# A change to a kernel

A Trainium2 kernel in raw Bass for eight cores. Each change is traced through the code before it is run; then its result is given, and at the end why.

## The inputs

From the reference program:

~~~python
kernel_name = 'mk_adaln_d1_jaxref_2048_c56ccb'
def setup_inputs(seed: int = 0):
    np.random.seed(seed)
    _w = jnp.asarray
    def _L0_attn_setup():
        import jax, jax.numpy as jnp
        import numpy as np
        HIDDEN = 2048
        N_HEADS = 16
        N_KV = 8
        HEAD_DIM = HIDDEN // N_HEADS
        GROUPS = N_HEADS // N_KV
        N_LAYERS = 28
        key = jax.random.key(seed)
        k0, k1, k2, k3, k4 = jax.random.split(key, 5)
        std = HIDDEN ** (-0.5)
        o_std = (2 * N_LAYERS) ** (-0.5)
        hidden_states = jax.random.normal(k0, (1, 2048, HIDDEN), dtype=jnp.float32)
        wq = jax.random.normal(k1, (N_HEADS * HEAD_DIM, HIDDEN), dtype=jnp.float32) * std
        wk = jax.random.normal(k2, (N_KV * HEAD_DIM, HIDDEN), dtype=jnp.float32) * std
        wv = jax.random.normal(k3, (N_KV * HEAD_DIM, HIDDEN), dtype=jnp.float32) * std
        wo = jax.random.normal(k4, (HIDDEN, HIDDEN), dtype=jnp.float32) * o_std
        return {'hidden_states': hidden_states, 'wq': wq, 'wk': wk, 'wv': wv, 'wo': wo}
    _L0_attn_in = _L0_attn_setup()
    def _L0_ffn_setup():
        import jax, jax.numpy as jnp
        import numpy as np
        TOP_K = 2
        EPS = 1e-06
        key = jax.random.key(seed)
        ks = jax.random.split(key, 5)
        B, S, D, E = (4, 2048, 2048, 8)
        sd = 1.0 / np.sqrt(D)
        return {'x': jax.random.normal(ks[0], (B, S, D), jnp.float32), 'router_w': jax.random.normal(ks[1], (D, E), jnp.float32) * sd, 'router_b': jnp.zeros((E,), jnp.float32), 'expert_w': jax.random.normal(ks[2], (E, D, D), jnp.float32) * sd, 'expert_b': jnp.zeros((E, D), jnp.float32), 'proj_w': jax.random.normal(ks[3], (D, D), jnp.float32) * sd, 'proj_b': jnp.zeros((D,), jnp.float32), 'norm_w': jnp.ones((D,), jnp.float32)}
    _L0_ffn_in = _L0_ffn_setup()
    _L0_c = _w((lambda *s: np.random.randn(*s).astype(np.float32) * 0.05)(2, 2048))
    _L0_wmod = _w((lambda *s: np.random.randn(*s).astype(np.float32) * 0.05)(2048, 6 * 2048) * (2048 ** -0.5))
    _d = {
        "L0_attn_hidden_states": _L0_attn_in["hidden_states"],
        "L0_attn_wq": _L0_attn_in["wq"],
        "L0_attn_wk": _L0_attn_in["wk"],
        "L0_attn_wv": _L0_attn_in["wv"],
        "L0_attn_wo": _L0_attn_in["wo"],
        "L0_ffn_router_w": _L0_ffn_in["router_w"],
        "L0_ffn_router_b": _L0_ffn_in["router_b"],
        "L0_ffn_expert_w": _L0_ffn_in["expert_w"],
        "L0_ffn_expert_b": _L0_ffn_in["expert_b"],
        "L0_ffn_proj_w": _L0_ffn_in["proj_w"],
        "L0_ffn_proj_b": _L0_ffn_in["proj_b"],
        "L0_ffn_norm_w": _L0_ffn_in["norm_w"],
        "L0_c": _L0_c,
        "L0_wmod": _L0_wmod,
    }
    _x0 = _d["L0_attn_hidden_states"]
    _d["L0_attn_hidden_states"] = jax.random.normal(jax.random.fold_in(jax.random.key(seed), 1), (2, 4096, 2048), dtype=_x0.dtype)
    del _x0
    return _d
~~~

## The kernel

This version passes the check below. Parts that the changes do not touch are left out, as marked.

~~~python
import numpy as np
from contextlib import ExitStack
import concourse.bass as bass
import concourse.mybir as mybir
from concourse.bass_utils import run_bass_kernel_spmd
F32 = mybir.dt.float32
BF16 = mybir.dt.bfloat16
U8 = mybir.dt.uint8
I32 = mybir.dt.int32
U32 = mybir.dt.uint32
AF = mybir.ActivationFunctionType
ALU = mybir.AluOpType
AX = mybir.AxisListType.X
D = 2048
DC = 16
S = 4096
T = 1024
NG = 8
E = 8
KB = 1024
NEG_BIG = -1e30
NTC = S // 128
NB = S // 512
VW = 132
NIT = 32
STEPS = 16
MODS = (2, 3, 4, 5)
CSUM_IT = (9, 13, 17, 25)
NOV = 15
NBK = E + NOV
EC = 256
NCH = D // EC
RING = 11
NSTG = 6
NEO = 4
def _place(nc, backing, name, shape, dtype, off):
    per_part = int(np.prod(shape[1:])) * mybir.dt.size(dtype)
    limit = int(np.prod(backing.shape[1:])) * mybir.dt.size(backing.dtype)
    assert off + per_part <= limit, (name, off, per_part, limit)
    base = nc.lookup_mloc(backing).addr
    return nc.alloc_sbuf_tensor_at(name, list(shape), dtype, offset=base + off)
def build_program():
    nc = bass.Bass("TRN2", target_bir_lowering=False)
    xb = nc.dram_tensor("xb", [S, D], F32, kind="ExternalInput")
    wq_h = nc.dram_tensor("wq_h", [16, 128, DC, 128], F32, kind="ExternalInput")
    wk_t = nc.dram_tensor("wk_t", [D, 1024], F32, kind="ExternalInput")
    wv_t = nc.dram_tensor("wv_t", [D, 1024], F32, kind="ExternalInput")
    wo_h = nc.dram_tensor("wo_h", [128, DC, D], F32, kind="ExternalInput")
    router_w = nc.dram_tensor("router_w", [D, E], F32, kind="ExternalInput")
    router_b = nc.dram_tensor("router_b", [1, E], F32, kind="ExternalInput")
    expert_w = nc.dram_tensor("expert_w", [NCH, E, 128, DC, EC], F32, kind="ExternalInput")
    expert_b = nc.dram_tensor("expert_b", [E, D], F32, kind="ExternalInput")
    proj_w = nc.dram_tensor("proj_w", [128, DC, D], F32, kind="ExternalInput")
    proj_b = nc.dram_tensor("proj_b", [1, D], F32, kind="ExternalInput")
    norm_w = nc.dram_tensor("norm_w", [1, D], F32, kind="ExternalInput")
    cvec = nc.dram_tensor("cvec", [1, D], F32, kind="ExternalInput")
    wmod = nc.dram_tensor("wmod", [D, 6 * D], F32, kind="ExternalInput")
    yout = nc.dram_tensor("yout", [T, D], F32, kind="ExternalOutput")
    ks = nc.dram_tensor("ks", [NG, 128, S], BF16, kind="Internal")
    vs = nc.dram_tensor("vs", [NG, 128, NTC, VW], BF16, kind="Internal")
    x2s = nc.dram_tensor("x2s", [T, D], F32, kind="Internal")
    rows = nc.dram_tensor("rows", [2, D], F32, kind="Internal")
    xs = nc.dram_tensor("xs", [E * T, D], BF16, kind="Internal")
    h2s = nc.dram_tensor("h2s", [8, 128, DC * 128], BF16, kind="Internal")
    eo = nc.dram_tensor("eo", [NBK * 128, D], BF16, kind="Internal")
    arena = nc.alloc_sbuf_tensor("arena", [128, 201 * KB], U8)
    def at(name, shape, dtype, off):
        return _place(nc, arena, name, shape, dtype, off)
# ... lines 69 to 74 left out
    vst = at("vst", [128, 2, 4, 4, VW], BF16, 168 * KB)
# ... lines 76 to 89 left out
    before = at("before", [128, 128], BF16, 81 * KB)
# ... lines 91 to 103 left out
    xt = at("xt", [128, NBK, DC, 128], BF16, 0)
    ebc = at("ebc", [16, D], BF16, 92 * KB)
    ebf = at("ebf", [16, D], F32, 96 * KB)
    eos = at("eos", [128, NEO, EC], BF16, 96 * KB)
    wr = at("wr", [128, RING * DC * EC], BF16, 104 * KB)
    stg = at("stg", [128, NSTG, D], BF16, 168 * KB)
    ebh = at("ebh", [16, D], BF16, 193 * KB)
    ebl = at("ebl", [16, D], BF16, 0)
    slf = at("slf", [1, 2, NCH, NOV], F32, 8 * KB)
    big = at("big", [128, 2, 16, E], F32, 199 * KB)
    sli = at("sli", [1, NCH, NOV], I32, 200 * KB)
    oneh = at("oneh", [16, NBK, 128], BF16, 193 * KB)
    pws = [at("pw0", [128, 8, D], BF16, 0), at("pw1", [128, 4, D], BF16, 176 * KB),
           at("pw2", [128, 4, D], BF16, 104 * KB)]
    gb = at("gb", [128, 2, 2, D], BF16, 32 * KB)
    ct = at("ct", [128, 2, D], BF16, 48 * KB)
    cfr = at("cfr", [128, 2, DC, 128], BF16, 56 * KB)
    x2r = at("x2r", [128, 2, D], F32, 64 * KB)
    cpr = at("cpr", [128, D], F32, 80 * KB)
    h2r = at("h2r", [128, 2, DC, 128], BF16, 120 * KB)
    yt = at("yt", [128, 3, D], F32, 128 * KB)
    pb_b = at("pb_b", [128, D], F32, 152 * KB)
    s3_b = at("s3_b", [128, D], F32, 160 * KB)
    junk = at("junk", [128, 5, 512], BF16, 168 * KB)
    ident = nc.alloc_sbuf_tensor("ident", [128, 128], BF16)
    identf = nc.alloc_sbuf_tensor("identf", [128, 128], F32)
    ones_row = nc.alloc_sbuf_tensor("ones_row", [1, 128], F32)
    ones_col_bf = nc.alloc_sbuf_tensor("ones_col_bf", [128, 1], BF16)
    ones_col = nc.alloc_sbuf_tensor("ones_col", [128, 1], F32)
    ones8 = nc.alloc_sbuf_tensor("ones8", [8, 128], F32)
    dg8 = nc.alloc_sbuf_tensor("dg8", [8, 8], F32)
    km8 = nc.alloc_sbuf_tensor("km8", [8, 1], F32)
    kmx = nc.alloc_sbuf_tensor("kmx", [128, NG], F32)
    kmb = nc.alloc_sbuf_tensor("kmb", [128, NG], F32)
    qmx = nc.alloc_sbuf_tensor("qmx", [128, 8], F32)
    qg1 = nc.alloc_sbuf_tensor("qg1", [128, 1], F32)
    bt = nc.alloc_sbuf_tensor("bt", [128, 4], F32)
    sff = nc.alloc_sbuf_tensor("sff", [128, DC], F32)
    modfm = nc.alloc_sbuf_tensor("modfm", [128, 6, DC], F32)
    gsc = nc.alloc_sbuf_tensor("gsc", [128, DC], F32)
    gsc2 = nc.alloc_sbuf_tensor("gsc2", [128, DC], F32)
    bno = nc.alloc_sbuf_tensor("bno", [128, 2, 24], F32)
    bna = nc.alloc_sbuf_tensor("bna", [128, 2, 2], F32)
    st1 = nc.alloc_sbuf_tensor("st1", [128, 2, 2], F32)
    sc = nc.alloc_sbuf_tensor("sc", [1, 16], F32)
    nwfm = nc.alloc_sbuf_tensor("nwfm", [128, DC], F32)
    rcp = nc.alloc_sbuf_tensor("rcp", [128, 8], F32)
    rb_b = nc.alloc_sbuf_tensor("rb_b", [128, 8, E], F32)
    ridx = nc.alloc_sbuf_tensor("ridx", [128, 8, E], F32)
    sfm = nc.alloc_sbuf_tensor("sfm", [128, DC], BF16)
    cfm = nc.alloc_sbuf_tensor("cfm", [128, DC], F32)
    rwb = nc.alloc_sbuf_tensor("rwb", [128, DC, E], BF16)
    logits = nc.alloc_sbuf_tensor("logits", [128, 2, E], F32)
    lsc = nc.alloc_sbuf_tensor("lsc", [128, E], F32)
    lmx = nc.alloc_sbuf_tensor("lmx", [128, 1], F32)
    msc = nc.alloc_sbuf_tensor("msc", [128, 6, 8], F32)
    oh = nc.alloc_sbuf_tensor("oh", [128, 8, 2, E], F32)
    mkb = nc.alloc_sbuf_tensor("mkb", [128, 8, E], BF16)
    cumb = nc.alloc_sbuf_tensor("cumb", [128, 8, E], BF16)
    ecol = nc.alloc_sbuf_tensor("ecol", [128, E], F32)
    pcol = nc.alloc_sbuf_tensor("pcol", [128, 1], F32)
    pm = nc.alloc_sbuf_tensor("pm", [16, 4], F32)
    posx = nc.alloc_sbuf_tensor("posx", [128, 3, E], F32)
    posf = nc.alloc_sbuf_tensor("posf", [128, 8, 2], F32)
    posi = nc.alloc_sbuf_tensor("posi", [128, 8, 2], U32)
    cnt = nc.alloc_sbuf_tensor("cnt", [128, 4, E], F32)
    jv = nc.alloc_sbuf_tensor("jv", [128, 4, NOV], F32)
    gidx = nc.alloc_sbuf_tensor("gidx", [128, NOV], U32)
    pv = nc.alloc_sbuf_tensor("pv", [128, 4, 16], F32)
    eri = nc.alloc_sbuf_tensor("eri", [128, 16], U32)
    s3fm = nc.alloc_sbuf_tensor("s3fm", [128, DC], F32)
    ssq = nc.alloc_sbuf_tensor("ssq", [128, 8, 4], F32)
    rrms = nc.alloc_sbuf_tensor("rrms", [128, 8, 3], F32)
    bias_g = nc.alloc_sbuf_tensor("bias_g", [128, 2], F32)
    consts = nc.alloc_sbuf_tensor("consts", [128, 8], F32)
    P = [nc.alloc_psum_tensor(f"p{i}", [128, 512], F32) for i in range(4)]
    PS = nc.alloc_psum_tensor("ps4", [128, 4, 512], F32)
    def wo_at(jc, i):
        return wos[jc // 8][:, jc % 8, i * 512:(i + 1) * 512]
    def pw_at(dc, i):
        p, c = (0, dc) if dc < 8 else (dc // 4 - 1, dc % 4)
        return pws[p][:, c, i * 512:(i + 1) * 512]
    def u_tile(tc):
        return u_rings[tc % 4 // 2][:, tc % 2, :]
    def w_slot(n, e):
        return (n * E + e) % RING
    def last_bank(t, i):
        return PS[:, i, :] if t % 2 == 0 else P[i][:, :]
    with ExitStack() as stack:
        def sem(name):
            return stack.enter_context(nc.semaphore(name))
        s_init = sem("s_init")
# ... lines 196 to 205 left out
        s_ha = sem("s_ha")
        s_hv = sem("s_hv")
        s_hm = sem("s_hm")
        s_ones = sem("s_ones")
        s_wk = sem("s_wk")
        s_wv = sem("s_wv")
        s_kg = sem("s_kg")
# ... lines 213 to 260 left out
        s_row = sem("s_row")
        s_gab = sem("s_gab")
        s_pn = sem("s_pn")
        s_ridx = sem("s_ridx")
        s_rw = sem("s_rw")
        s_rb = sem("s_rb")
        s_lg = sem("s_lg")
        s_con = sem("s_con")
# ... lines 269 to 276 left out
        s_gi = sem("s_gi")
# ... lines 278 to 283 left out
        s_gq = sem("s_gq")
        s_xa = sem("s_xa")
        s_xv = sem("s_xv")
        s_we = [sem(f"s_we{i}") for i in range(RING)]
        s_em = sem("s_em")
        s_si = sem("s_si")
        s_eo = [sem(f"s_eo{i}") for i in range(NEO)]
# ... lines 291 to 308 left out
        def _(sp):
# ... lines 310 to 369 left out
            def spill_h2(tc):
                sp.wait_ge(s_h2, 4 * (tc + 1))
                sp.dma_start(out=bass.AP(h2s, tc * 128 * D, [[D, 128], [128, DC], [1, 128]]),
                             in_=h2[:, :, tc * 128:(tc + 1) * 128]).then_inc(s_hs, 16)
# ... lines 374 to 386 left out
                sp.wait_ge(s_xs[i], 64)
            for r in range(2):
                sp.dma_start(out=ebf[8 * r:8 * r + 8, :], in_=expert_b[:, :]).then_inc(s_ebl, 16)
            for k in range(NCH * NBK):
                n, b = k // NBK, k % NBK
                sp.wait_ge(s_si, k + 1)
                sp.dma_start(out=bass.AP(eo, b * 128 * D + n * EC, [[D, 128], [1, EC]]),
                             in_=eos[:, k % NEO, :]).then_inc(s_eo[k % NEO], 16)
            for tc in range(2):
                sp.dma_start(out=h2r[:, tc, :, :],
                             in_=bass.AP(h2s, tc * 128 * D, [[D, 128], [1, D]])).then_inc(s_h2r[tc], 16)
            sp.dma_start(out=pb_b[:, :], in_=bass.AP(proj_b, 0, [[0, 128], [1, D]])).then_inc(s_pn, 16)
            sp.dma_start(out=s3_b[:, :], in_=bass.AP(rows, D, [[0, 128], [1, D]])).then_inc(s_pn, 16)
            for tc in range(8):
                if tc >= 2:
# ... lines 402 to 408 left out
        def _(g):
# ... lines 410 to 415 left out
            g.memset(ones_row[:, :], 1.0).then_inc(s_init, 1)
            g.memset(ones_col[:, :], 1.0).then_inc(s_init, 1)
            g.memset(ones8[:, :], 1.0).then_inc(s_init, 1)
            g.memset(ones_col_bf[:, :], 1.0).then_inc(s_init, 1)
            g.memset(consts[:, 0:1], 1e-5).then_inc(s_init, 1)
            g.memset(consts[:, 1:2], 1e-6).then_inc(s_init, 1)
            g.memset(consts[:, 2:3], 1.0 / float(D)).then_inc(s_init, 1)
            g.memset(consts[:, 3:4], float(1.0 / np.sqrt(128.0))).then_inc(s_init, 1)
            g.memset(consts[:, 4:5], 1.0 / 128.0).then_inc(s_init, 1)
            g.memset(vst[:, :, :, :, 128:VW], 1.0).then_inc(s_ones, 1)
            for e in range(E):
                g.memset(ridx[:, :, e:e + 1], float(E - e)).then_inc(s_ridx, 1)
            g.dma_start(out=rwb[:, :, :], in_=bass.AP(router_w, 0, [[8, 128], [1024, DC], [1, 8]]),
                        allow_slow_non_contiguous=True).then_inc(s_rw, 16)
            for n in range(32):
                if n >= 4:
# ... lines 432 to 464 left out
            def load_head(hd):
                if hd >= 3:
                    g.wait_ge(s_qm, 2 * (hd - 3) + 2)
                g.dma_start(out=wq[:, hd % 3, :, :],
                            in_=bass.AP(wq_h, hd * 128 * 2048, [[2048, 128], [1, 2048]])).then_inc(s_wq[hd % 3], 16)
# ... lines 470 to 477 left out
                            in_=bass.AP(wo_h, i * 2 * D, [[DC * D, 128], [1, 2 * D]])).then_inc(s_wo, 16)
            def load_weights(w):
                s = w % RING
                if w >= RING:
                    g.wait_ge(s_em, NBK * ((w - RING) // E + 1))
                elif w == 0:
                    g.wait_ge(s_x2, 32)
                elif w == 8:
                    g.wait_ge(s_gq, 4 * NBK)
                g.dma_start(out=wr[:, s * DC * EC:(s + 1) * DC * EC],
                            in_=bass.AP(expert_w, w * 128 * DC * EC,
                                        [[DC * EC, 128], [1, DC * EC]])).then_inc(s_we[s], 16)
            def load_first(b):
                if b >= NSTG:
                    g.wait_ge(s_gq, 4 * (b - NSTG + 1))
                g.dma_start(out=stg[:, b % NSTG, :],
                            in_=bass.AP(xs, b * T * D, [[D, 128], [1, D]])).then_inc(s_gl[b % NSTG], 16)
            def load_further(j):
                b = E + j
                g.wait_ge(s_gq, 4 * (b - NSTG + 1))
                g.indirect_dma_start(out=stg[:, b % NSTG, :], out_offset=None, in_=xs[:, :],
                                     in_offset=bass.IndirectOffsetOnAxis(ap=gidx[:, j:j + 1], axis=0),
                                     ).then_inc(s_gl[b % NSTG], 16)
            g.wait_ge(s_z, 128)
            for tc in range(8):
# ... lines 503 to 505 left out
                                         out_offset=bass.IndirectOffsetOnAxis(ap=posi[:, tc, i:i + 1], axis=0),
                                         in_=u_tile(tc), in_offset=None).then_inc(s_sc[tc % 4], 16)
                if tc == 6:
                    load_weights(0)
                    load_weights(1)
            g.wait_ge(s_lg, 8)
            g.wait_ge(s_hs, 128)
            for i in range(4):
                g.wait_ge(s_sc[i], 64)
            for b in range(NSTG):
                load_first(b)
            load_weights(2)
            for b in range(NSTG, E):
                load_first(b)
            load_weights(3)
            g.wait_ge(s_gi, 1)
            for w in range(4, 8):
                load_weights(w)
                for j in range(4 * (w - 4), min(NOV, 4 * (w - 3))):
                    load_further(j)
            for w in range(8, NCH * E):
                load_weights(w)
            def load_proj(i):
                p, c = (0, 2 * i) if i < 4 else (i // 2 - 1, i % 2 * 2)
                g.dma_start(out=pws[p][:, c:c + 2, :],
                            in_=bass.AP(proj_w, i * 2 * D, [[DC * D, 128], [1, 2 * D]])).then_inc(s_pw, 16)
            def load_outputs(tc):
                if tc >= 2:
                    g.wait_ge(s_ct, tc - 1)
                for i in range(2):
                    g.indirect_dma_start(out=gb[:, tc % 2, i, :], out_offset=None, in_=eo[:, :],
                                         in_offset=bass.IndirectOffsetOnAxis(
                                             ap=eri[:, 2 * tc + i:2 * tc + i + 1], axis=0),
                                         ).then_inc(s_gb[tc % 2], 16)
            g.wait_ge(s_em, NBK * (NCH - 1))
            for i in range(4, 7):
                load_proj(i)
            g.wait_ge(s_em, NBK * (NCH - 1) + E)
            for i in range(4):
                load_proj(i)
            g.wait_ge(s_em, NBK * NCH)
            g.wait_ge(s_er, 1)
            for i in range(NEO):
                g.wait_ge(s_eo[i], 16 * (NCH * NBK // NEO))
            load_outputs(0)
            load_proj(7)
            for tc in range(1, 8):
                load_outputs(tc)
        @block.tensor
        def _(pe):
            def four_transposes(out, src, c0, done):
                for j in range(4):
                    ins = pe.matmul(out[:, j * 128:(j + 1) * 128], src(c0 + j), ident[:, :],
                                    start=True, stop=True)
                ins.then_inc(done, 1)
# ... lines 561 to 570 left out
            def k_norms(n):
                pe.wait_ge(s_ksq, n + 1)
                b, gg = n // 8, n % 8
                for i in range(4):
                    ins = pe.matmul(P[3][:, gg * 32 + b * 4 + i:gg * 32 + b * 4 + i + 1],
                                    ksq[:, n % 4, i * 128:(i + 1) * 128], ones_col_bf[:, 0:1],
                                    start=True, stop=True)
                ins.then_inc(s_kn, 1)
# ... lines 579 to 589 left out
            def q_norms(m):
                pe.wait_ge(s_qsq, m + 1)
                for i in range(4):
                    ins = pe.matmul(P[2][:, i:i + 1], qsq[:, i * 128:(i + 1) * 128], ones_col_bf[:, 0:1],
                                    start=True, stop=True)
                ins.then_inc(s_qn, 1)
            def bias_row(gg):
                pe.wait_ge(s_qg, gg + 1)
                pe.matmul(P[3][0:1, 0:128], qg1[:, 0:1], identf[:, :], start=True, stop=True).then_inc(s_b1, 1)
            def bias_col(gg):
                pe.wait_ge(s_b2, gg + 1)
                pe.matmul(P[3][:, 0:1], ones_row[0:1, :], sc[0:1, 0:1], start=True, stop=True).then_inc(s_b3, 1)
            def scores(u):
                n, kp = u // STEPS, u % STEPS
                gg = n // 4
                for i in range(2):
                    kc = 2 * kp + i
                    ins = pe.matmul(PS[:, u % 2 * 2 + i, :], kgs[gg % 2][:, kc * 128:(kc + 1) * 128],
                                    qu[:, n % 8, :], start=True, stop=True)
                ins.then_inc(s_st, 1)
# ... lines 610 to 620 left out
            def attn_transposes(n):
                pe.wait_ge(s_atm, n + 1)
                four_transposes(P[3], lambda qs: atm[:, qs, :], 0, s_at)
            def column_sums(v, lo, hi):
                if lo == 0:
                    pe.wait_ge(s_acc, DC * (v + 1))
                for c in range(lo, hi):
                    ins = pe.matmul(P[3][:, c:c + 1], acc[:, v % 2, c * 128:(c + 1) * 128], ones_col[:, 0:1],
                                    start=True, stop=True)
                if hi == DC:
                    ins.then_inc(s_cs, 1)
            def turn_group(n, grp):
                if grp == 0:
                    pe.wait_ge(s_u2, n + 1)
                q = 4 * n + grp
                if q >= 2:
                    pe.wait_ge(s_h2, q - 1)
                four_transposes(P[q % 2], lambda c: u_tile(n)[:, c * 128:(c + 1) * 128],
                                grp * 4, s_tp2)
            def route_tile(n):
                pe.wait_ge(s_h2, 4 * (n + 1))
                if n > 0:
                    pe.wait_ge(s_mk, n)
                for dc in range(DC):
                    ins = pe.matmul(P[2][:, 8 * n:8 * n + 8], h2[:, dc, n * 128:(n + 1) * 128], rwb[:, dc, :],
                                    start=(dc == 0), stop=(dc == DC - 1))
                ins.then_inc(s_lg, 1)
# ... lines 648 to 656 left out
            def turn_block(b):
                pe.wait_ge(s_gl[b % NSTG], 16 * (b // NSTG + 1))
                for grp in range(4):
                    q = 4 * b + grp
                    if q >= 4:
                        pe.wait_ge(s_xa if q % 2 == 0 else s_xv, (q - 4) // 2 + 1)
                    elif q == 2:
                        pe.wait_ge(s_gi, 1)
                    four_transposes(P[q % 4], lambda c: stg[:, b % NSTG, c * 128:(c + 1) * 128], 4 * grp, s_gq)
            def block_out(n, b, weights):
                k = NBK * n + b
                if k >= 4:
                    pe.wait_ge(s_si, k - 3)
                if n == 0:
                    pe.wait_ge(s_xa, 2 * (b + 1))
                    pe.wait_ge(s_xv, 2 * (b + 1))
                bank = PS[:, k % 4, 0:EC]
                for dc in range(DC):
                    pe.matmul(bank, xt[:, b, dc, :], weights(dc), start=(dc == 0), stop=False)
                if k == 0:
                    pe.wait_ge(s_eb, 1)
                pe.matmul(bank, oneh[:, b, :], ebc[:, n * EC:(n + 1) * EC], start=False, stop=True).then_inc(s_em, 1)
            def first_block(n, e):
                s = w_slot(n, e)
                pe.wait_ge(s_we[s], 16 * ((n * E + e) // RING + 1))
                block_out(n, e, lambda dc: wr[:, (s * DC + dc) * EC:(s * DC + dc + 1) * EC])
            def further_block(n, j, offset):
                v = pe.snap(offset, donate=False, min_val=0, max_val=(RING - 1) * DC * EC)
                cache = pe.get_value_cache()
                k = NBK * n + E + j
                pe.wait_ge(s_si, k - 3)
                if n == 0:
                    pe.wait_ge(s_xa, 2 * (E + j + 1))
                    pe.wait_ge(s_xv, 2 * (E + j + 1))
                bank = PS[:, k % 4, 0:EC]
                for dc in range(DC):
                    place = v + dc * EC
                    ap = wr[:, bass.ds(place, EC)]
                    pe.matmul(bank, xt[:, E + j, dc, :], ap, start=(dc == 0), stop=False)
                    low = pe.lower_ap(ap)
                    for value in ((place, place * 2) if dc else (place * 2,)):
                        pe.free_register(cache.lookup(value).val)
                    pe.free_register(type(offset)(low.regref, offset.engine))
                pe.free_register(v.val)
                pe.matmul(bank, oneh[:, E + j, :], ebc[:, n * EC:(n + 1) * EC],
                          start=False, stop=True).then_inc(s_em, 1)
            pe.wait_ge(s_init, 11)
            pe.wait_ge(s_silu, 1)
            for n in range(32):
                pe.wait_ge(s_wm[n % 4], 16 * (n // 4 + 1))
# ... lines 707 to 815 left out
            pe.wait_ge(s_wo, 128)
            pe.wait_ge(s_qnr, NIT)
            pe.wait_ge(s_rw, 16)
            pe.wait_ge(s_con, 63)
            pe.matmul(P[3][:, 136:137], before[:, :], ones_col_bf[:, 0:1], start=True, stop=True).then_inc(s_pc, 1)
            for tc in range(8):
                for i in range(4):
# ... lines 823 to 844 left out
            pe.wait_ge(s_pos, 8)
            pe.matmul(P[3][:, 128:136], ones_bf[:, :], cumb[:, 7, :], start=True, stop=True).then_inc(s_rk, 1)
            for e in range(E):
                turn_block(e)
            offs = [pe.alloc_register(f"off{j}") for j in range(NOV)]
            for n in range(NCH):
                for e in range(E):
                    first_block(n, e)
                    if n == 0:
                        for j in range(2 * e, min(NOV, 2 * e + 2)):
                            turn_block(E + j)
                if n == 0:
                    pe.wait_ge(s_gi, 2)
                pe.reg_load(offs, sli[0:1, n, :])
                for j in range(NOV):
                    further_block(n, j, offs[j])
            def turn_sum(tc, i):
                if i == 0:
                    pe.wait_ge(s_ct, tc + 1)
                if tc >= 2:
                    pe.wait_ge(s_ty, 4 * (tc - 2) + i + 1)
                four_transposes(last_bank(tc, i), lambda c: ct[:, tc % 2, c * 128:(c + 1) * 128], 4 * i, s_ctp)
            pe.wait_ge(s_si, NCH * NBK)
            for i in range(4):
                turn_sum(0, i)
# ... lines 870 to 884 left out
        def _(v):
            own = [0]
            def then(ins):
                own[0] += 1
                ins.then_inc(s_v, 1)
                v.wait_ge(s_v, own[0])
            def first_stats(tc):
                sl = tc % 2
                v.wait_ge(s_x[tc % 3], 16 * (tc // 3 + 1))
                for q4 in range(4):
                    ins = v.bn_stats(bno[:, sl, q4 * 6:(q4 + 1) * 6], xin[:, tc % 3, q4 * 512:(q4 + 1) * 512])
                then(ins)
                v.bn_aggr(bna[:, sl, :], bno[:, sl, :]).then_inc(s_va1, 1)
# ... lines 898 to 905 left out
            def first_norm_block(b):
                first_stats(4 * b)
                for tc in range(4 * b, 4 * b + 4):
                    if tc % 4 < 3:
                        first_stats(tc + 1)
                    first_norm(tc)
            def gate(vi):
                then(v.tensor_scalar(gsc[:, :], modfm[:, vi, :], 0.0, None, ALU.is_ge))
                then(v.tensor_scalar(gsc[:, :], gsc[:, :], 2.0, -1.0, ALU.mult, ALU.add))
                then(v.tensor_scalar_mul(gsc2[:, :], modfm[:, vi, :], -1.0))
                then(v.tensor_max(modfm[:, vi, :], modfm[:, vi, :], gsc2[:, :]))
                then(v.tensor_scalar_max(modfm[:, vi, :], modfm[:, vi, :], 0.25))
                v.tensor_mul(modfm[:, vi, :], modfm[:, vi, :], gsc[:, :]).then_inc(s_md, 1)
            def q_evict(m):
                if m >= 8:
                    v.wait_ge(s_st, STEPS * (m - 7))
                v.wait_ge(s_qm, m + 1)
                v.tensor_copy(qu[:, m % 8, :], P[2][:, :]).then_inc(s_qev, 1)
                v.wait_ge(s_qev, m + 1)
                v.tensor_mul(qsq[:, :], qu[:, m % 8, :], qu[:, m % 8, :]).then_inc(s_qsq, 1)
            def q_largest(m):
                v.wait_ge(s_qn, m + 1)
                v.reduce_max(qmx[:, m % 8:m % 8 + 1], P[2][:, 0:4], AX).then_inc(s_qnr, 1)
            def bias_qmax(gg):
                v.wait_ge(s_qnr, 4 * gg + 4)
                v.reduce_max(qg1[:, 0:1], qmx[:, gg % 2 * 4:gg % 2 * 4 + 4], AX).then_inc(s_qg, 1)
# ... lines 932 to 945 left out
            def sums_out(n):
                v.wait_ge(s_av, STEPS * (n + 1))
                v.tensor_copy(avs[:, 0:2, :], P[0][:, 0:258].rearrange("p (a b) -> p a b", a=2))
                v.tensor_copy(avs[:, 2:4, :], P[1][:, 0:258].rearrange("p (a b) -> p a b", a=2)).then_inc(s_avev, 1)
            def normalize(n):
                v.wait_ge(s_avev, n + 1)
                then(v.reciprocal(rcp[:, 0:4], avs[:, :, 128]))
                for qs in range(4):
                    ins = v.tensor_scalar_mul(atm[:, qs, :], avs[:, qs, 0:128], rcp[:, qs:qs + 1])
                ins.then_inc(s_atm, 1)
            def attn_out(n):
                v.wait_ge(s_at, n + 1)
                v.tensor_copy(attn_fm[:, n // 2, n % 2 * 512:(n % 2 + 1) * 512], P[3][:, :]).then_inc(s_atev, 1)
# ... lines 959 to 969 left out
            def best(lg, largest, onehot):
                then(v.reduce_max(largest, lg, AX))
                then(v.scalar_tensor_tensor(lsc[:, :], lg, largest, ridx[:, 0, :], ALU.is_equal, ALU.mult))
                then(v.reduce_max(lmx[:, :], lsc[:, :], AX))
                then(v.tensor_scalar(onehot, lsc[:, :], lmx[:, 0:1], None, ALU.is_equal))
# ... lines 975 to 995 left out
            def over(row, n):
                return row.unsqueeze(1).to_broadcast([128, n, E])
# ... lines 998 to 1015 left out
            def ring_offsets():
                then(v.tensor_add(slf[:, 0, :, :], jv[0:1, 0, :].unsqueeze(1).to_broadcast([1, NCH, NOV]),
                                  cring[:, :, :]))
                then(v.tensor_scalar(slf[:, 1, :, :], slf[:, 0, :, :], float(RING), -float(RING),
                                     ALU.is_ge, ALU.mult))
                then(v.tensor_add(slf[:, 0, :, :], slf[:, 0, :, :], slf[:, 1, :, :]))
                v.tensor_scalar_mul(sli[:, :, :], slf[:, 0, :, :], float(DC * EC)).then_inc(s_gi, 1)
# ... lines 1023 to 1033 left out
            def output_rows():
                pairs = oh[:, :, :, :].rearrange("p t i e -> p (t i) e")
                pos = posf[:, :, :].rearrange("p t i -> p (t i)")
                v.tensor_mul(big[:, 0, :, :], pairs, over(ecol[:, :], 16))
                then(v.tensor_mul(big[:, 1, :, :], pairs, over(cnt[:, 3, :], 16)))
                v.reduce_sum(pv[:, 0, :], big[:, 0, :, :], AX)
                then(v.reduce_sum(pv[:, 1, :], big[:, 1, :, :], AX))
                then(v.scalar_tensor_tensor(pv[:, 2, :], pv[:, 0, :], -float(T), pos, ALU.mult, ALU.add))
                then(v.tensor_scalar(pv[:, 1, :], pv[:, 1, :], 128.0, float((E - 1) * 128), ALU.mult, ALU.add))
                then(v.scalar_tensor_tensor(pv[:, 0, :], pv[:, 0, :], 128.0, pv[:, 1, :], ALU.mult, ALU.subtract))
                then(v.tensor_scalar(pv[:, 3, :], pv[:, 2, :], 128.0, None, ALU.is_lt))
                then(v.tensor_mul(pv[:, 0, :], pv[:, 0, :], pv[:, 3, :]))
                then(v.tensor_add(pv[:, 1, :], pv[:, 1, :], pv[:, 2, :]))
                v.tensor_add(eri[:, :], pv[:, 0, :], pv[:, 1, :]).then_inc(s_er, 1)
            v.wait_ge(s_init, 11)
            for b in range(3):
                first_norm_block(b)
                if b < 2:
# ... lines 1052 to 1131 left out
            normalize(NIT - 1)
            attn_out(NIT - 1)
            v.wait_ge(s_gab, 16)
            v.wait_ge(s_con, 63)
            v.wait_ge(s_ridx, E)
            v.wait_ge(s_rb, 16)
            v.wait_ge(s_pc, 1)
            then(v.tensor_copy(pcol[:, :], P[3][:, 136:137]))
# ... lines 1140 to 1178 left out
            for b in range(NBK):
                for grp in (1, 3):
                    q = 4 * b + grp
                    v.wait_ge(s_gq, q + 1)
                    for j in range(4):
                        c = 4 * grp + j
                        ins = v.tensor_scalar(xt[:, b, c, :], P[q % 4][:, j * 128:(j + 1) * 128],
                                              modfm[:, 4, c:c + 1], modfm[:, 3, c:c + 1], ALU.mult, ALU.add)
                    ins.then_inc(s_xv, 1)
            output_rows()
            v.wait_ge(s_sig, 1)
            then(v.tensor_scalar(msc[:, 5, :], msc[:, 4, :], -1.0, 1.0, ALU.mult, ALU.add))
            def weigh(tc):
                v.wait_ge(s_gb[tc % 2], 32 * (tc // 2 + 1))
                if tc > 0:
                    v.wait_ge(s_ct, tc)
                then(v.tensor_scalar_mul(cpr[:, :], gb[:, tc % 2, 0, :], msc[:, 4, tc:tc + 1]))
                if tc >= 2:
                    v.wait_ge(s_ctp, 4 * (tc - 1))
                v.scalar_tensor_tensor(ct[:, tc % 2, :], gb[:, tc % 2, 1, :], msc[:, 5, tc:tc + 1], cpr[:, :],
                                       ALU.mult, ALU.add).then_inc(s_ct, 1)
            def finish(tc):
                sl = tc % 3
                v.wait_ge(s_fs, tc + 1)
                then(v.reciprocal(rrms[:, tc, 2:3], rrms[:, tc, 1:2]))
                then(v.scalar_tensor_tensor(yt[:, sl, :], yt[:, sl, :], rrms[:, tc, 2:3], s3_b[:, :],
                                            ALU.mult, ALU.mult))
                v.wait_ge(s_x2r[tc % 2], 16 * (tc // 2 + 1))
                v.tensor_add(yt[:, sl, :], yt[:, sl, :], x2r[:, tc % 2, :]).then_inc(s_fo, 1)
# ... lines 1208 to 1210 left out
            for tc in range(8):
                if tc >= 3:
                    v.wait_ge(s_out[tc % 3], 16 * (tc // 3))
                for i in range(4):
                    col = slice(i * 512, (i + 1) * 512)
                    v.wait_ge(s_pm, 4 * tc + i + 1)
                    v.tensor_add(yt[:, tc % 3, col], last_bank(tc, i), pb_b[:, col]).then_inc(s_ty, 1)
                if tc + 2 < 8:
                    weigh(tc + 2)
                if tc > 0:
                    finish(tc - 1)
            finish(7)
        @block.scalar
        def _(a):
            a.wait_ge(s_init, 11)
            a.wait_ge(s_c, 16)
            a.activation(sfm[:, :], cfm[:, :], AF.Silu)
            a.activation(sff[:, :], cfm[:, :], AF.Silu).then_inc(s_silu, 1)
            def first_std(tc):
                a.wait_ge(s_va1, tc + 1)
                a.activation(st1[:, tc % 2, 1:2], bna[:, tc % 2, 1:2], AF.Sqrt,
                             bias=consts[:, 0:1]).then_inc(s_std1, 1)
# ... lines 1233 to 1236 left out
                    a.wait_ge(s_tp, DC * b + dc + 1)
                    a.copy(hown[:, b, dc, :], P[0][:, :]).then_inc(s_ha, 1)
            a.wait_ge(s_mod, 1)
            a.wait_ge(s_ones, 1)
            def store_k(n):
                a.wait_ge(s_kvev, 16 * (n // 8) + n % 8 + 1)
                a.dma_start(out=bass.AP(ks, n % 8 * 128 * S + n // 8 * 512, [[S, 128], [1, 512]]),
                            in_=kst[:, n % 4, :]).then_inc(s_kst[n % 4], 16)
            def store_v(b, hf):
                a.wait_ge(s_kvev, 16 * b + 8 + 4 * hf + 4)
                a.dma_start(out=bass.AP(vs, hf * 4 * 128 * NTC * VW + b * 4 * VW,
                                        [[NTC * VW, 128], [128 * NTC * VW, 4], [1, 4 * VW]]),
                            in_=vst[:, hf, :, :, :].rearrange("p g t w -> p g (t w)")).then_inc(s_vst[hf], 16)
# ... lines 1250 to 1300 left out
            def modulate(b):
                for grp in (0, 2):
                    q = 4 * b + grp
                    a.wait_ge(s_gq, q + 1)
                    for j in range(4):
                        c = 4 * grp + j
                        ins = a.activation(xt[:, b, c, :], P[q % 4][:, j * 128:(j + 1) * 128], AF.Identity,
                                           bias=modfm[:, 3, c:c + 1], scale=modfm[:, 4, c:c + 1])
                    ins.then_inc(s_xa, 1)
# ... lines 1310 to 1315 left out
            for n in range(NCH):
                for b in range(NBK):
                    k = NBK * n + b
                    a.wait_ge(s_em, k + 1)
                    if k >= NEO:
                        a.wait_ge(s_eo[k % NEO], 16 * (k // NEO))
                    a.activation(eos[:, k % NEO, :], PS[:, k % 4, 0:EC], AF.Silu).then_inc(s_si, 1)
                    if n == 0 and b < E:
                        for j in range(2 * b, min(NOV, 2 * b + 2)):
                            modulate(E + j)
            def sum_out(tc):
                for i in range(4):
                    if tc >= 2 and i == 0:
                        a.wait_ge(s_pm, 4 * (tc - 1))
                    a.wait_ge(s_ctp, 4 * tc + i + 1)
                    a.copy(cfr[:, tc % 2, 4 * i:4 * i + 4, :],
                           last_bank(tc, i).rearrange("p (c t) -> p c t", c=4)).then_inc(s_cf, 1)
# ... lines 1333 to 1356 left out
_NC_CACHE = {}
def _get_nc():
    if "nc" not in _NC_CACHE:
        _NC_CACHE["nc"] = build_program()
    return _NC_CACHE["nc"]
# ... lines 1362 to 1399 left out
~~~

## The check

Each version is built for the chip and then run in the instruction-level simulator with its race detector on. The run must end, and the outputs must be finite and agree with the reference within bounds. A version can fail by a data race, a semaphore race, a deadlock, NaN or inf, wrong values, a read of memory that it has not written, or a refusal by the build. The simulator fills memory that was never written with NaN and refuses most reads of bytes that still belong to an earlier tile.

## Change 1, to the kernel above

~~~diff
--- before.py
+++ after.py
@@ -28,9 +28,11 @@
 CSUM_IT = (9, 13, 17, 25)
 NOV = 15
 NBK = E + NOV
-EC = 256
+EC = 128
 NCH = D // EC
-RING = 11
+RING = 18
+NWE = 11
+NCOPY = 3
 NSTG = 6
 NEO = 4
 def _place(nc, backing, name, shape, dtype, off):
@@ -104,8 +106,9 @@
     xt = at("xt", [128, NBK, DC, 128], BF16, 0)
     ebc = at("ebc", [16, D], BF16, 92 * KB)
     ebf = at("ebf", [16, D], F32, 96 * KB)
-    eos = at("eos", [128, NEO, EC], BF16, 96 * KB)
-    wr = at("wr", [128, RING * DC * EC], BF16, 104 * KB)
+    eos = at("eos", [128, NBK, 2 * EC], BF16, 96 * KB)
+    wr = at("wr", [128, RING * DC * EC], BF16, 108 * KB)
+    wc = at("wc", [128, NCOPY, DC * EC], BF16, 180 * KB)
     stg = at("stg", [128, NSTG, D], BF16, 168 * KB)
     ebh = at("ebh", [16, D], BF16, 193 * KB)
     ebl = at("ebl", [16, D], BF16, 0)
@@ -113,18 +116,18 @@
     big = at("big", [128, 2, 16, E], F32, 199 * KB)
     sli = at("sli", [1, NCH, NOV], I32, 200 * KB)
     oneh = at("oneh", [16, NBK, 128], BF16, 193 * KB)
-    pws = [at("pw0", [128, 8, D], BF16, 0), at("pw1", [128, 4, D], BF16, 176 * KB),
-           at("pw2", [128, 4, D], BF16, 104 * KB)]
+    pws = [at("pw0", [128, 8, D], BF16, 0), at("pw1", [128, 4, D], BF16, 116 * KB),
+           at("pw2", [128, 4, D], BF16, 132 * KB)]
     gb = at("gb", [128, 2, 2, D], BF16, 32 * KB)
     ct = at("ct", [128, 2, D], BF16, 48 * KB)
     cfr = at("cfr", [128, 2, DC, 128], BF16, 56 * KB)
     x2r = at("x2r", [128, 2, D], F32, 64 * KB)
     cpr = at("cpr", [128, D], F32, 80 * KB)
-    h2r = at("h2r", [128, 2, DC, 128], BF16, 120 * KB)
-    yt = at("yt", [128, 3, D], F32, 128 * KB)
-    pb_b = at("pb_b", [128, D], F32, 152 * KB)
-    s3_b = at("s3_b", [128, D], F32, 160 * KB)
-    junk = at("junk", [128, 5, 512], BF16, 168 * KB)
+    h2r = at("h2r", [128, 2, DC, 128], BF16, 193 * KB)
+    yt = at("yt", [128, 3, D], F32, 148 * KB)
+    pb_b = at("pb_b", [128, D], F32, 172 * KB)
+    s3_b = at("s3_b", [128, D], F32, 180 * KB)
+    junk = at("junk", [128, 5, 512], BF16, 188 * KB)
     ident = nc.alloc_sbuf_tensor("ident", [128, 128], BF16)
     identf = nc.alloc_sbuf_tensor("identf", [128, 128], F32)
     ones_row = nc.alloc_sbuf_tensor("ones_row", [1, 128], F32)
@@ -206,7 +209,6 @@
         s_ha = sem("s_ha")
         s_hv = sem("s_hv")
         s_hm = sem("s_hm")
-        s_ones = sem("s_ones")
         s_wk = sem("s_wk")
         s_wv = sem("s_wv")
         s_kg = sem("s_kg")
@@ -261,7 +263,6 @@
         s_row = sem("s_row")
         s_gab = sem("s_gab")
         s_pn = sem("s_pn")
-        s_ridx = sem("s_ridx")
         s_rw = sem("s_rw")
         s_rb = sem("s_rb")
         s_lg = sem("s_lg")
@@ -284,7 +285,8 @@
         s_gq = sem("s_gq")
         s_xa = sem("s_xa")
         s_xv = sem("s_xv")
-        s_we = [sem(f"s_we{i}") for i in range(RING)]
+        s_we = [sem(f"s_we{i}") for i in range(NWE)]
+        s_cp = sem("s_cp")
         s_em = sem("s_em")
         s_si = sem("s_si")
         s_eo = [sem(f"s_eo{i}") for i in range(NEO)]
@@ -387,11 +389,13 @@
                 sp.wait_ge(s_xs[i], 64)
             for r in range(2):
                 sp.dma_start(out=ebf[8 * r:8 * r + 8, :], in_=expert_b[:, :]).then_inc(s_ebl, 16)
-            for k in range(NCH * NBK):
-                n, b = k // NBK, k % NBK
-                sp.wait_ge(s_si, k + 1)
-                sp.dma_start(out=bass.AP(eo, b * 128 * D + n * EC, [[D, 128], [1, EC]]),
-                             in_=eos[:, k % NEO, :]).then_inc(s_eo[k % NEO], 16)
+            for m in range(NCH // 2 * NBK):
+                n, b = m // NBK, m % NBK
+                if m >= NEO:
+                    sp.wait_ge(s_eo[m % NEO], 16 * (m // NEO))
+                sp.wait_ge(s_si, NBK * (2 * n + 1) + b + 1)
+                sp.dma_start(out=bass.AP(eo, b * 128 * D + n * 2 * EC, [[D, 128], [1, 2 * EC]]),
+                             in_=eos[:, b, :]).then_inc(s_eo[m % NEO], 16)
             for tc in range(2):
                 sp.dma_start(out=h2r[:, tc, :, :],
                              in_=bass.AP(h2s, tc * 128 * D, [[D, 128], [1, D]])).then_inc(s_h2r[tc], 16)
@@ -422,9 +426,9 @@
             g.memset(consts[:, 2:3], 1.0 / float(D)).then_inc(s_init, 1)
             g.memset(consts[:, 3:4], float(1.0 / np.sqrt(128.0))).then_inc(s_init, 1)
             g.memset(consts[:, 4:5], 1.0 / 128.0).then_inc(s_init, 1)
-            g.memset(vst[:, :, :, :, 128:VW], 1.0).then_inc(s_ones, 1)
+            g.memset(vst[:, :, :, :, 128:VW], 1.0).then_inc(s_init, 1)
             for e in range(E):
-                g.memset(ridx[:, :, e:e + 1], float(E - e)).then_inc(s_ridx, 1)
+                g.memset(ridx[:, :, e:e + 1], float(E - e)).then_inc(s_init, 1)
             g.dma_start(out=rwb[:, :, :], in_=bass.AP(router_w, 0, [[8, 128], [1024, DC], [1, 8]]),
                         allow_slow_non_contiguous=True).then_inc(s_rw, 16)
             for n in range(32):
@@ -478,15 +482,19 @@
                             in_=bass.AP(wo_h, i * 2 * D, [[DC * D, 128], [1, 2 * D]])).then_inc(s_wo, 16)
             def load_weights(w):
                 s = w % RING
+                if w >= NWE:
+                    g.wait_ge(s_we[w % NWE], 16 * (w // NWE))
                 if w >= RING:
-                    g.wait_ge(s_em, NBK * ((w - RING) // E + 1))
+                    n, e = (w - RING) // E, (w - RING) % E
+                    g.wait_ge(s_em, NBK * n + e + 1)
+                    g.wait_ge(s_cp, NOV * (n + 1))
                 elif w == 0:
                     g.wait_ge(s_x2, 32)
-                elif w == 8:
+                elif w == 15:
                     g.wait_ge(s_gq, 4 * NBK)
                 g.dma_start(out=wr[:, s * DC * EC:(s + 1) * DC * EC],
                             in_=bass.AP(expert_w, w * 128 * DC * EC,
-                                        [[DC * EC, 128], [1, DC * EC]])).then_inc(s_we[s], 16)
+                                        [[DC * EC, 128], [1, DC * EC]])).then_inc(s_we[w % NWE], 16)
             def load_first(b):
                 if b >= NSTG:
                     g.wait_ge(s_gq, 4 * (b - NSTG + 1))
@@ -506,24 +514,26 @@
                                          out_offset=bass.IndirectOffsetOnAxis(ap=posi[:, tc, i:i + 1], axis=0),
                                          in_=u_tile(tc), in_offset=None).then_inc(s_sc[tc % 4], 16)
                 if tc == 6:
-                    load_weights(0)
-                    load_weights(1)
+                    for w in range(4):
+                        load_weights(w)
             g.wait_ge(s_lg, 8)
             g.wait_ge(s_hs, 128)
             for i in range(4):
                 g.wait_ge(s_sc[i], 64)
             for b in range(NSTG):
                 load_first(b)
-            load_weights(2)
+            for w in range(4, 6):
+                load_weights(w)
             for b in range(NSTG, E):
                 load_first(b)
-            load_weights(3)
+            for w in range(6, 8):
+                load_weights(w)
             g.wait_ge(s_gi, 1)
-            for w in range(4, 8):
+            for w in range(8, 14):
                 load_weights(w)
-                for j in range(4 * (w - 4), min(NOV, 4 * (w - 3))):
+                for j in range(3 * (w - 8), min(NOV, 3 * (w - 7))):
                     load_further(j)
-            for w in range(8, NCH * E):
+            for w in range(14, NCH * E):
                 load_weights(w)
             def load_proj(i):
                 p, c = (0, 2 * i) if i < 4 else (i // 2 - 1, i % 2 * 2)
@@ -538,7 +548,8 @@
                                              ap=eri[:, 2 * tc + i:2 * tc + i + 1], axis=0),
                                          ).then_inc(s_gb[tc % 2], 16)
             g.wait_ge(s_em, NBK * (NCH - 1))
-            for i in range(4, 7):
+            g.wait_ge(s_cp, NOV * (NCH - 1))
+            for i in range(4, 8):
                 load_proj(i)
             g.wait_ge(s_em, NBK * (NCH - 1) + E)
             for i in range(4):
@@ -546,10 +557,8 @@
             g.wait_ge(s_em, NBK * NCH)
             g.wait_ge(s_er, 1)
             for i in range(NEO):
-                g.wait_ge(s_eo[i], 16 * (NCH * NBK // NEO))
-            load_outputs(0)
-            load_proj(7)
-            for tc in range(1, 8):
+                g.wait_ge(s_eo[i], 16 * (NCH * NBK // 2 // NEO))
+            for tc in range(8):
                 load_outputs(tc)
         @block.tensor
         def _(pe):
@@ -677,30 +686,14 @@
                     pe.wait_ge(s_eb, 1)
                 pe.matmul(bank, oneh[:, b, :], ebc[:, n * EC:(n + 1) * EC], start=False, stop=True).then_inc(s_em, 1)
             def first_block(n, e):
-                s = w_slot(n, e)
-                pe.wait_ge(s_we[s], 16 * ((n * E + e) // RING + 1))
+                w, s = n * E + e, w_slot(n, e)
+                pe.wait_ge(s_we[w % NWE], 16 * (w // NWE + 1))
                 block_out(n, e, lambda dc: wr[:, (s * DC + dc) * EC:(s * DC + dc + 1) * EC])
-            def further_block(n, j, offset):
-                v = pe.snap(offset, donate=False, min_val=0, max_val=(RING - 1) * DC * EC)
-                cache = pe.get_value_cache()
-                k = NBK * n + E + j
-                pe.wait_ge(s_si, k - 3)
-                if n == 0:
-                    pe.wait_ge(s_xa, 2 * (E + j + 1))
-                    pe.wait_ge(s_xv, 2 * (E + j + 1))
-                bank = PS[:, k % 4, 0:EC]
-                for dc in range(DC):
-                    place = v + dc * EC
-                    ap = wr[:, bass.ds(place, EC)]
-                    pe.matmul(bank, xt[:, E + j, dc, :], ap, start=(dc == 0), stop=False)
-                    low = pe.lower_ap(ap)
-                    for value in ((place, place * 2) if dc else (place * 2,)):
-                        pe.free_register(cache.lookup(value).val)
-                    pe.free_register(type(offset)(low.regref, offset.engine))
-                pe.free_register(v.val)
-                pe.matmul(bank, oneh[:, E + j, :], ebc[:, n * EC:(n + 1) * EC],
-                          start=False, stop=True).then_inc(s_em, 1)
-            pe.wait_ge(s_init, 11)
+            def further_block(n, j):
+                c = NOV * n + j
+                pe.wait_ge(s_cp, c + 1)
+                block_out(n, E + j, lambda dc: wc[:, c % NCOPY, dc * EC:(dc + 1) * EC])
+            pe.wait_ge(s_init, 20)
             pe.wait_ge(s_silu, 1)
             for n in range(32):
                 pe.wait_ge(s_wm[n % 4], 16 * (n // 4 + 1))
@@ -816,7 +809,7 @@
             pe.wait_ge(s_wo, 128)
             pe.wait_ge(s_qnr, NIT)
             pe.wait_ge(s_rw, 16)
-            pe.wait_ge(s_con, 63)
+            pe.wait_ge(s_con, 71)
             pe.matmul(P[3][:, 136:137], before[:, :], ones_col_bf[:, 0:1], start=True, stop=True).then_inc(s_pc, 1)
             for tc in range(8):
                 for i in range(4):
@@ -846,18 +839,14 @@
             pe.matmul(P[3][:, 128:136], ones_bf[:, :], cumb[:, 7, :], start=True, stop=True).then_inc(s_rk, 1)
             for e in range(E):
                 turn_block(e)
-            offs = [pe.alloc_register(f"off{j}") for j in range(NOV)]
             for n in range(NCH):
                 for e in range(E):
                     first_block(n, e)
                     if n == 0:
                         for j in range(2 * e, min(NOV, 2 * e + 2)):
                             turn_block(E + j)
-                if n == 0:
-                    pe.wait_ge(s_gi, 2)
-                pe.reg_load(offs, sli[0:1, n, :])
                 for j in range(NOV):
-                    further_block(n, j, offs[j])
+                    further_block(n, j)
             def turn_sum(tc, i):
                 if i == 0:
                     pe.wait_ge(s_ct, tc + 1)
@@ -1045,7 +1034,7 @@
                 then(v.tensor_mul(pv[:, 0, :], pv[:, 0, :], pv[:, 3, :]))
                 then(v.tensor_add(pv[:, 1, :], pv[:, 1, :], pv[:, 2, :]))
                 v.tensor_add(eri[:, :], pv[:, 0, :], pv[:, 1, :]).then_inc(s_er, 1)
-            v.wait_ge(s_init, 11)
+            v.wait_ge(s_init, 20)
             for b in range(3):
                 first_norm_block(b)
                 if b < 2:
@@ -1132,8 +1121,7 @@
             normalize(NIT - 1)
             attn_out(NIT - 1)
             v.wait_ge(s_gab, 16)
-            v.wait_ge(s_con, 63)
-            v.wait_ge(s_ridx, E)
+            v.wait_ge(s_con, 71)
             v.wait_ge(s_rb, 16)
             v.wait_ge(s_pc, 1)
             then(v.tensor_copy(pcol[:, :], P[3][:, 136:137]))
@@ -1186,6 +1174,24 @@
                                               modfm[:, 4, c:c + 1], modfm[:, 3, c:c + 1], ALU.mult, ALU.add)
                     ins.then_inc(s_xv, 1)
             output_rows()
+            offs = [v.alloc_register(f"off{j}") for j in range(NOV)]
+            cache = v.get_value_cache()
+            v.wait_ge(s_gi, 2)
+            for n in range(NCH):
+                v.reg_load(offs, sli[0:1, n, :])
+                for w in range(n * E, (n + 1) * E):
+                    v.wait_ge(s_we[w % NWE], 16 * (w // NWE + 1))
+                for j in range(NOV):
+                    c = NOV * n + j
+                    if c >= NCOPY:
+                        v.wait_ge(s_em, NBK * ((c - NCOPY) // NOV) + E + (c - NCOPY) % NOV + 1)
+                    place = v.snap(offs[j], donate=False, min_val=0, max_val=(RING - 1) * DC * EC)
+                    tile = wr[:, bass.ds(place, DC * EC)]
+                    v.tensor_copy(wc[:, c % NCOPY, :], tile).then_inc(s_cp, 1)
+                    low = v.lower_ap(tile)
+                    v.free_register(cache.lookup(place * 2).val)
+                    v.free_register(type(offs[j])(low.regref, offs[j].engine))
+                    v.free_register(place.val)
             v.wait_ge(s_sig, 1)
             then(v.tensor_scalar(msc[:, 5, :], msc[:, 4, :], -1.0, 1.0, ALU.mult, ALU.add))
             def weigh(tc):
@@ -1222,7 +1228,7 @@
             finish(7)
         @block.scalar
         def _(a):
-            a.wait_ge(s_init, 11)
+            a.wait_ge(s_init, 20)
             a.wait_ge(s_c, 16)
             a.activation(sfm[:, :], cfm[:, :], AF.Silu)
             a.activation(sff[:, :], cfm[:, :], AF.Silu).then_inc(s_silu, 1)
@@ -1237,7 +1243,6 @@
                     a.wait_ge(s_tp, DC * b + dc + 1)
                     a.copy(hown[:, b, dc, :], P[0][:, :]).then_inc(s_ha, 1)
             a.wait_ge(s_mod, 1)
-            a.wait_ge(s_ones, 1)
             def store_k(n):
                 a.wait_ge(s_kvev, 16 * (n // 8) + n % 8 + 1)
                 a.dma_start(out=bass.AP(ks, n % 8 * 128 * S + n // 8 * 512, [[S, 128], [1, 512]]),
@@ -1317,9 +1322,11 @@
                 for b in range(NBK):
                     k = NBK * n + b
                     a.wait_ge(s_em, k + 1)
-                    if k >= NEO:
-                        a.wait_ge(s_eo[k % NEO], 16 * (k // NEO))
-                    a.activation(eos[:, k % NEO, :], PS[:, k % 4, 0:EC], AF.Silu).then_inc(s_si, 1)
+                    if n >= 2 and n % 2 == 0:
+                        m = NBK * (n // 2 - 1) + b
+                        a.wait_ge(s_eo[m % NEO], 16 * (m // NEO + 1))
+                    a.activation(eos[:, b, n % 2 * EC:(n % 2 + 1) * EC], PS[:, k % 4, 0:EC],
+                                 AF.Silu).then_inc(s_si, 1)
                     if n == 0 and b < E:
                         for j in range(2 * b, min(NOV, 2 * b + 2)):
                             modulate(E + j)
~~~

### Trace

1. The hunks in order.
   - Constants: `EC` 256→128, so `NCH` 8→16; `RING` 18; new `NWE`=11, `NCOPY`=3.
   - Layout: `eos` becomes [128, 23, 256], `wr` moves to 108 KB, new `wc` at 180 KB; `pw1`, `pw2`, `h2r`, `yt`, `pb_b`, `s3_b`, `junk` move.
   - Semaphores: `s_ones` and `s_ridx` fold into `s_init` (11→20); `s_we` has 11 entries; `s_cp` is new.
   - SP: one store per pair of rounds.
   - GpSimd: new guards in `load_weights`, a regrouped load order, `load_proj(4..7)` together, new final `s_eo` count.
   - PE: `further_block` reads `wc` statically; `reg_load` is gone; `s_con` 63→71.
   - DVE: new loop of register-addressed copies `wr`→`wc`.
   - ACT: writes half rows of `eos`, with a wait on the older store.

2. Sizes.
   - `eos`: 23·256·2 = 11776 B from 96 KB ends at 107.5 KB, below 108.
   - `wr`: 18·16·128·2 = 73728 B, 108..180 KB. `wc`: 3·4096 B, 180..192 KB.
   - `oneh` ends at 198.75 KB. `sli`: 16·15·4 = 960 B from 200 KB, inside 201 KB.
   - `h2r`: 8192 B from 193 KB ends exactly at 201 KB, and `_place` allows equality.
   - `slf` doubles to 1920 B from 8 KB. The place of `cring` is in left-out lines, so their distance is not settled.

3. Start counts. The old `s_init` reached 11; the `vst` memset adds 1 and the eight `ridx` memsets add 8, giving 20. PE, DVE and ACT all wait for 20 before anything else, which covers the removed `s_ones` and `s_ridx` waits. `s_con` rises by 8, as does `NCH`. The routing constants are left out; one increment per round fits 63+8 = 71, and the passing code had 63 at `NCH`=8.

4. Load semaphores. Load w increments `s_we[w % 11]`, and for w>=11 GpSimd first waits `16 * (w // 11)`. For w=11 that is `s_we[0]`>=16, load 0 complete; for w=127, `s_we[6]`>=176, eleven loads complete. Two loads on one semaphore are never in flight together, so the partial counts the Trainium skill warns of (DMA page: increments of two in-flight DMAs on one semaphore mix) cannot satisfy a wait early. PE waits 16 for w=0, 32 for w=11, 192 for w=127: matching.

5. Does a load overwrite a live slot? w=18 reuses slot 0 of w=0: n=0, e=0, waits `s_em`>=1 and `s_cp`>=15. All round-0 copies and that first block are over. w=26 waits `s_em`>=24 and `s_cp`>=30. w=127 reuses 109: n=13, e=5, `s_em`>=305 and `s_cp`>=210. Both readers of `wr` are covered by these two waits.

6. Can those waits form a cycle? Copies of round n need loads 8n..8n+7. The last of them, if beyond the ring, needs copies of round (8n+7-18)//8 <= n-2. Copy c needs further block c-3, which needs copy c-3 and earlier first blocks. Round 0: PE turns all 23 blocks inside its first-block loop; DVE's `xt` loop ends with `s_gq`>=92, then copies 0..2 go and `further_block(0,0)` proceeds. GpSimd issues all `load_further` by w=12 (j = 12..14), ahead of the `s_gq` 92 wait at w=15. The first-block loop needs only w=0..7. No cycle.

7. `stg` and the ring. Slots 15..17 are 168..180 KB, over `stg`. w=15 waits `s_gq`>=92, all transposes complete, and w=16, 17 follow on the queue. Slot 14 ends at 168 KB. `wc` lies over `stg` 180..192 KB; DVE has waited for the same 92 in its `xt` loop before the first copy.

8. Earlier regions. Is a byte taken sooner than before? Old loads 0, 1 covered 104..120 KB at `tc == 6`; new loads 0..3 cover 108..124 KB, so 120..124 KB is taken before `s_lg`, `s_hs` and `s_sc`. Whatever lives there is declared in left-out lines; this cannot be settled from the page. Loads 6, 7 reach 132..140 KB, 136..140 formerly after `s_gi`>=1; `load_first(6)` waits `s_gq`>=4, and q=2 on PE waits `s_gi`>=1, so that order survives.

9. Copy buffer. c=3 waits `s_em` >= 0+8+0+1 = 9, `further_block(0,0)` complete. c=17: c-3=14, waits 23. c=18: waits 23+8+1 = 32, block (1, E+0). c=239: c-3=236, round 15, j=11: 345+8+12 = 365. PE waits `s_cp`>=c+1 and reads slot c%3. Each slot has write→read→write order.

10. Registers. DVE waits `s_gi`>=2, so `sli` has been written, then `reg_load`s per round. The snap bound is 17·2048 and the slice 2048 elements, ending at 36864, the whole `wr` row. Offsets are multiples of `DC * EC` from `ring_offsets`, which uses `RING`; base at most 17 plus expert 7 is 24, so one subtraction of 18 suffices provided `cring` holds n·8 mod `RING`. The release sequence mirrors PE's old dc=0 case: product, lowered reference, snapped value. Source and target are both SBUF bf16, legal for VectorE.

11. Output buffer. ACT at even n>=2 waits for store m = 23(n/2-1)+b: n=2, b=0 waits `s_eo[0]`>=16. SP issues store m only after `s_si` >= 23(2n+1)+b+1 (24 for m=0, 368 for m=183), so both halves are present. SP also waits `16 * (m // NEO)` before reusing a semaphore. Odd rounds write the other half after ACT already held for that row. 184 stores over 4 semaphores give 46 each; GpSimd's final wait is 16·46. The first `eos` write follows `s_em`>=1, which includes `s_eb`, so `ebf` under it is finished.

12. PE reads. `block_out` waits `s_si`>=k-3 for its bank from k = 4 on, and in round 0 waits `s_xa`, `s_xv`. The first matmul of each group has `start` and the bias matmul ends it. Columns `n*EC` run to 2048.

13. Final stage.
    - Round 15 holds slots 12..17, 0, 1; `pw1` and `pw2` take slots 2..9, guarded by `s_em`>=345 and `s_cp`>=225, rounds through 14 complete.
    - `pw0` over `xt` blocks 0..7 waits for 353.
    - `pb_b` (slots 16, 17), `s3_b` (`wc`) and `h2r` (`oneh`, `big`, `sli`) are loaded by SP after `s_si`>=368, which follows every PE read, every DVE copy and, before those, `output_rows` and the last `reg_load`.
    - `yt` waits `s_pm`; `junk` at 188..193 KB is used in the left-out ACT tail.
    - The partial `s_pw` waits, if any, are left out; the total stays eight loads.

14. Weighing. No printed line breaks an order or a count. The unsettled places are the early load at 120..124 KB, the place of `cring`, and the host packing. The riskiest new access is the copy from `wr` at a register offset, closed by DVE's `s_we` waits on one side and by `g.wait_ge(s_cp, NOV * (n + 1))` on the other. The forecast is a pass; if something fails, a race at 120..124 KB is the likeliest.

Verdict before the run: it passes the check (chance of passing: 77 in 100).

### Result

The version passed the check.

## Why change 1 passed

A near version failed with a semaphore race:

~~~text
SemaphoreRace: Activation (I-28966) waits for semaphore $230 s_eo0 >= 16, which can be met by SP (I-402) (incremented it to 16) and also by SP (I-442) (incremented it to 96): on hardware the wait may pass after either.
~~~

From that version to this one:

~~~diff
--- before.py
+++ after.py
@@ -392,4 +392,6 @@
             for m in range(NCH // 2 * NBK):
                 n, b = m // NBK, m % NBK
+                if m >= NEO:
+                    sp.wait_ge(s_eo[m % NEO], 16 * (m // NEO))
                 sp.wait_ge(s_si, NBK * (2 * n + 1) + b + 1)
                 sp.dma_start(out=bass.AP(eo, b * 128 * D + n * 2 * EC, [[D, 128], [1, 2 * EC]]),
~~~

The weak place is the reuse of `eos` across 184 stores that share four semaphores. ACT, before rewriting row b at n = 2, waits `s_eo[m % NEO]` for store m; for m = 0 that is `s_eo[0]` >= 16.

In the near version SP issued a pair's 23 stores as `s_si` allowed, with nothing holding store 4 behind store 0. Six of the first pair's stores add to `s_eo[0]`: m = 0, 4, 8, 12, 16, 20. The sixth takes it to 96, which is the second increment in the message (likely m = 20; the message gives no m). Sixteen counts could then be a mixture, while store 0 still reads row 0 that ACT is about to overwrite.

The added `sp.wait_ge(s_eo[m % NEO], 16 * (m // NEO))` holds store 4 until 16, and store 20 until 80. A value of 16 therefore means store 0 alone, complete.

The deciding rule is the Trainium skill's DMA page: in-flight DMAs sharing a semaphore fill each other's counts, so a wait for only part of their total can pass before the DMA it is meant for has landed. The message applies it.

In the starting kernel ACT's wait `16 * (k // NEO)` before every activation from k = 4 on, with SP behind `s_si` k + 1, kept one store in flight per semaphore. The change moved ACT's wait to even rounds only.

The trace in hindsight. The forecast was right. Step 11 decided it: it pairs ACT's wait with store m and notes that SP "also waits `16 * (m // NEO)` before reusing a semaphore". It does not say what fails without that line; step 4 had given the reason for `s_we`.

Step 1 is false in "one store per pair of rounds": it is 23 per pair, 184 in all.

Step 8 missed that 128..132 KB (w = 5) is also taken earlier, now ahead of `load_first(6)`.

Step 6 is false in "PE turns all 23 blocks inside its first-block loop": `turn_block(e)` turns the first 8 before that loop, and only the 15 further blocks are turned inside it. The absence of a cycle does not depend on this.

Steps 2, 3, 8 and 13 leaned on left-out lines: the place of `cring`, `s_con` at 71, the owner of 120..124 KB, the `s_pw` waits. For the simulator the pass settles these; a chip was not run.

To carry over. When a change batches DMA stores and moves the consumer's wait to a later round, count how many stores on each shared semaphore can be in flight at that wait, and look for the line that holds the next store until the earlier one has fully counted.
